# A change to a kernel

A Trainium2 kernel in raw Bass. Each change is traced through the code before it is run; then its result is given, and at the end why.

## The inputs

The reference program's inputs, by name, type and shape:

~~~text
x: float32 [2, 128, 64, 64]
L0_conv_qkv_w: float32 [2, 384, 128]
L0_conv_qkv_b: float32 [2, 384]
L0_conv_rpb: float32 [2, 4, 13, 13]
L0_conv_proj_w: float32 [2, 128, 128]
L0_conv_proj_b: float32 [2, 128]
L0_conv_ln_g: float32 [128]
L0_conv_ln_b: float32 [128]
L1_conv_w_qkv: float32 [384, 128]
L1_conv_w_kernel: float32 [36, 96]
L1_conv_b_kernel: float32 [36]
L1_conv_w_proj: float32 [128, 128]
L1_conv_alpha: float32 []
L1_conv_beta: float32 []
L2_attn_Wq: float32 [128, 128]
L2_attn_bq: float32 [128]
L2_attn_Wk: float32 [128, 128]
L2_attn_bk: float32 [128]
L2_attn_Wv: float32 [128, 128]
L2_attn_bv: float32 [128]
L2_ffn_sigma: float32 [16]
L2_ffn_phi: float32 [4096, 16]
L2_ffn_M_u: float32 [4, 3, 128, 128]
L2_ffn_M_phi_plus: float32 [4, 16, 128, 128]
L2_ffn_M_phi_minus: float32 [4, 16, 128, 128]
L2_ffn_log_weights: float32 [4]
L2_ffn_gumbel: float32 [4]
L3_attn_Wq: float32 [128, 128]
L3_attn_Wk: float32 [128, 128]
L3_attn_Wv: float32 [128, 128]
L3_ffn_router_w: float32 [128, 8]
L3_ffn_router_b: float32 [8]
L3_ffn_expert_w: float32 [8, 128, 128]
L3_ffn_expert_b: float32 [8, 128]
~~~

## The kernel

This version passes the check below. Parts that the changes do not touch are left out, as marked.

~~~python
from contextlib import ExitStack, contextmanager
import numpy as np
import concourse.bass as bass
from concourse import mybir
F32 = mybir.dt.float32
F32R = mybir.dt.float32r
ALU = mybir.AluOpType
ACT = mybir.ActivationFunctionType
AX = mybir.AxisListType
ds = bass.ds
B, C, H, W = 2, 128, 64, 64
L = H * W
# ... lines 13 to 16 left out
HEADS, HD = 4, 32
# ... lines 18 to 126 left out
def na_keys_values(nc, T, K_img, w, layer, b):
    Y = T["Y"]
    with ExitStack() as ctx:
# ... lines 130 to 135 left out
        with S.block() as block:
# ... lines 137 to 153 left out
            def _(e):
                for n in range(2 * NCH):
                    u, g = divmod(n, 2)
# ... lines 157 to 190 left out
def na_attend(nc, T, K_img, w, bias, layer, b):
# ... lines 192 to 195 left out
    NT = 2 * CT
    NU = NT * HEADS
    scale = -float(HD) ** -0.5
    with ExitStack() as ctx:
# ... lines 200 to 202 left out
        q_masked = sb("na_qm", [128, HEADS, 128])
        q_high, q_low = ([sb(f"na_q{p}{i}", [128, HEADS, 128], F32R) for i in range(2)] for p in "hl")
        s_sb = [sb(f"na_s{i}", [128, NKEY]) for i in range(2)]
        p_sb = [sb(f"na_p{i}", [128, NKEY]) for i in range(2)]
        pt_sb = [sb(f"na_pt{i}", [128, 3 * 128]) for i in range(2)]
        nmax = sb("na_nmax", [128, 2])
        rsum = sb("na_rsum", [128, NT, HEADS])
        rinv = sb("na_rinv", [128, NT, HEADS])
        o_sb = [sb(f"na_o{i}", [128, 128]) for i in range(2)]
        ot_sb = [sb(f"na_ot{i}", [128, 128]) for i in range(2)]
        psQ = pb("na_psQ", [128, CH])
        psS = [pb(f"na_psS{i}", [128, CH]) for i in range(2)]
        psT = [pb(f"na_psT{i}", [128, CH]) for i in range(2)]
        psO = [pb(f"na_psO{i}", [128, CH]) for i in range(2)]
        psF = pb("na_psF", [128, CH])
        S = Stage(nc, ctx, [("v_loaded", 2 * CT), "q_in_psum", "q_copied", "q_rounded", "q_masked",
                            "q_split", "s_in_psum", "s_biased",
                            "p_done", "pt_in_psum", "pt_copied", "o_in_psum", "rinv_done", "o_scaled",
                            "ot_in_psum", "ot_copied", "proj_in_psum", "y_written"])
        with S.block() as block:
            @block.vector
            def _(e):
                for i in range(2):
                    e.memset(psT[i][:, :], 0.0)
        def body(rows):
            with S.block() as block:
                @block.sync
                def _(e):
                    for t in range(NT):
                        _, k0, _ = rows[t // CT]
                        c0 = COLSTART[t % CT]
                        for j, (n, off) in enumerate(zip(KROWS, (0, 5, 10))):
                            e.dma_start(v_in[0:n * RC, t, j, :], Vrows[ds(b * H + (k0 + off), n), c0:c0 + RC, :])\
                                .then_inc(S["v_loaded"][t], 16)
                    for t in range(NT):
                        e.wait_ge(S["v_loaded"][t], 16 * 3)
                @block.tensor
                def _(e):
                    def queries(t):
                        q0 = b * H + rows[t // CT][0]
                        if t >= 1:
                            e.wait_ge(S["q_copied"], t)
                        for g in range(2):
                            mm = e.matmul(psQ[:, g * 128:(g + 1) * 128], w["q"][g][:, :],
                                          Yrows[:, ds(q0, QR), (t % CT) * QC:(t % CT + 1) * QC], start=True, stop=True)
                        mm.then_inc(S["q_in_psum"], 1)
                    def scores(n):
                        t, h = divmod(n, HEADS)
                        k0, c0 = rows[t // CT][1], COLSTART[t % CT]
                        e.wait_ge(S["q_split"], t + 1)
                        if n >= 2:
                            e.wait_ge(S["s_biased"], n - 1)
                        keys = Krows[h // 2][:, ds(k0, RR), c0:c0 + RC]
                        e.matmul(psS[n % 2][:, 0:NKEY], q_low[t % 2][:, h, :], keys, start=True, stop=False)
                        e.matmul(psS[n % 2][:, 0:NKEY], q_high[t % 2][:, h, :], keys, start=False, stop=True)\
                            .then_inc(S["s_in_psum"], 1)
                    def transposes(n):
                        e.wait_ge(S["p_done"], n + 1)
                        if n >= 2:
                            e.wait_ge(S["pt_copied"], n - 1)
                        for j in range(3):
                            k = KROWS[j] * RC
                            tr = e.transpose(psT[n % 2][0:k, j * 128:(j + 1) * 128],
                                             p_sb[n % 2][:, KOFF[j]:KOFF[j] + k], T["ident"][:, :])
                        tr.then_inc(S["pt_in_psum"], 1)
                    def values(n):
                        t, h = divmod(n, HEADS)
                        e.wait_ge(S["pt_copied"], n + 1)
                        if h == 0:
                            e.wait_ge(S["v_loaded"][t], 16 * 3)
                            if t >= 2:
                                e.wait_ge(S["o_scaled"], t - 1)
                        for j in range(3):
                            k = KROWS[j] * RC
                            mm = e.matmul(psO[t % 2][:, h * 128:(h + 1) * 128],
                                          pt_sb[n % 2][0:k, j * 128:(j + 1) * 128], v_in[0:k, t, j, :],
                                          start=(j == 0), stop=(j == 2))
                        mm.then_inc(S["o_in_psum"], 1)
                    def turn_output(t):
                        e.wait_ge(S["o_scaled"], t + 1)
                        if t >= 1:
                            e.wait_ge(S["y_written"], t)
                        e.transpose(psF[:, 0:128], o_sb[t % 2][:, :], T["ident"][:, :]).then_inc(S["ot_in_psum"], 1)
                    def project(t):
# ... lines 287 to 308 stand in the diff
                spread_out = lambda q: q[:, :, :].unsqueeze(2).to_broadcast([128, 2, 2, 128])
                mask = T["headmask"][:, :].rearrange("p (g h) -> p g h", g=2).unsqueeze(3).to_broadcast([128, 2, 2, 128])
                @block.gpsimd
                def _(e):
                    for t in range(NT):
                        e.wait_ge(S["q_copied"], t + 1)
                        if t >= 2:
                            e.wait_ge(S["s_in_psum"], HEADS * (t - 1))
                        e.tensor_tensor(per_head(q_high[t % 2]), spread_out(q_sb[t % 2]), mask, ALU.mult)\
                            .then_inc(S["q_rounded"], 1)
                        e.wait_ge(S["q_rounded"], t + 1)
                        e.wait_ge(S["q_masked"], t + 1)
                        e.tensor_tensor(q_low[t % 2][:, :, :], q_masked[:, :, :], q_high[t % 2][:, :, :], ALU.subtract)\
                            .then_inc(S["q_split"], 1)
                @block.vector
                def _(e):
                    def normalise(t):
                        e.wait_ge(S["p_done"], HEADS * (t + 1))
                        e.reciprocal(rinv[:, t, :], rsum[:, t, :]).then_inc(S["rinv_done"], 1)
                        e.wait_ge(S["rinv_done"], t + 1)
                        e.wait_ge(S["o_in_psum"], HEADS * (t + 1))
                        if t >= 2:
                            e.wait_ge(S["ot_in_psum"], t - 1)
                        own = bass.AP(psO[t % 2], 0, [[CH, 128], [128 + HD, HEADS], [1, HD]])
                        e.tensor_tensor(o_sb[t % 2][:, :].rearrange("p (h d) -> p h d", h=HEADS), own,
                                        rinv[:, t, :].unsqueeze(2).to_broadcast([128, HEADS, HD]), ALU.mult)\
                            .then_inc(S["o_scaled"], 1)
                    def mask_queries(t):
                        e.wait_ge(S["q_copied"], t + 1)
                        if t >= 1:
# ... lines 339 to 348 stand in the diff
                        if n >= 2:
                            e.wait_ge(S["p_done"], n - 1)
# ... lines 351 to 357 stand in the diff
                def _(e):
                    def queries(t):
                        e.wait_ge(S["q_in_psum"], t + 1)
                        if t >= 2:
                            e.wait_ge(S["q_split"], t - 1)
                        for g in range(2):
                            op = e.activation(q_sb[t % 2][:, g, :], psQ[:, g * 128:(g + 1) * 128], ACT.Identity,
                                              bias=w["bq"][:, g:g + 1], scale=scale)
                        op.then_inc(S["q_copied"], 1)
                    def copy_turned(n):
                        e.wait_ge(S["pt_in_psum"], n + 1)
                        if n >= 2:
                            e.wait_ge(S["o_in_psum"], n - 1)
                        e.activation(pt_sb[n % 2][:, :], psT[n % 2][:, 0:3 * 128], ACT.Copy).then_inc(S["pt_copied"], 1)
                    def copy_output(t):
                        e.wait_ge(S["ot_in_psum"], t + 1)
                        if t >= 2:
                            e.wait_ge(S["proj_in_psum"], t - 1)
                        e.activation(ot_sb[t % 2][:, :], psF[:, 0:128], ACT.Copy).then_inc(S["ot_copied"], 1)
                    def write(t):
                        e.wait_ge(S["proj_in_psum"], t + 1)
                        q0 = b * H + rows[t // CT][0]
# ... lines 380 to 402 stand in the diff
        body([(0, 0, 0), (H - QR, H - RR, 2)])
        with nc.Fori(0, (H // QR - 2) // 2) as r:
            q0 = r * (2 * QR) + QR
            body([(q0, q0 - KW // 2, 1), (q0 + QR, q0 + (QR - KW // 2), 1)])
def neighbourhood_attention(nc, T):
    for layer in range(2):
        with ExitStack() as ctx:
            sb, _ = allocator(nc, ctx, f"_{layer}")
            K_img = [sb(f"na_K{g}", [128, L], F32R) for g in range(2)]
            bias = sb("na_bias", [128, 9, HEADS, NKEY])
            w = {k: sb("na_w" + k, [128, 128]) for k in "vp"}
            for k in "qk":
                w[k] = [sb(f"na_w{k}{g}", [128, 128]) for g in range(2)]
            w["bv"] = sb("na_bv", [128, 128])
            for k, n in (("bq", 2), ("bk", 2), ("bp", 1)):
                w[k] = sb("na_" + k, [128, n])
            T["headmask"] = sb("na_headmask", [128, HEADS])
            msk = sb("na_msk", [128, 9, NKEY])
            S = Stage(nc, ctx, ["w_loaded", "bias_loaded", "bq_done"])
            with S.block() as block:
                @block.sync
                def _(e):
                    loads = [(w[k][:, :], T["na_w"][layer, 2 + i, :, :]) for i, k in enumerate("vp")]
                    loads += [(w[k][g][:, :], T["na_wqk"][layer, i, g, :, :]) for i, k in enumerate("qk") for g in range(2)]
                    loads += [(w[k][:, :], T["na_bqk"][layer, i, :, :]) for i, k in enumerate(("bq", "bk"))]
                    loads += [(w["bv"][:, :], T["na_b"][layer, 2, :].partition_broadcast(128)),
                              (w["bp"][:, :], T["na_b"][layer, 3, :].unsqueeze(1)),
                              (T["headmask"][:, :], T["c_headmask"])]
                    for dst, src in loads:
                        e.dma_start(dst, src).then_inc(S["w_loaded"], 16)
                    e.wait_ge(S["w_loaded"], 16 * len(loads))
                @block.scalar
                def _(e):
                    e.dma_start(msk[:, :, :], T["c_namask"]).then_inc(S["bias_loaded"], 16)
                    for k in range(9):
                        e.dma_start(bias[:, k, :, :], T["na_bias"][layer, k, :, :, :]).then_inc(S["bias_loaded"], 16)
                    e.wait_ge(S["bias_loaded"], 160)
                @block.vector
                def _(e):
                    e.wait_ge(S["w_loaded"], 176)
                    e.tensor_scalar(w["bq"][:, :], w["bq"][:, :], -float(HD) ** -0.5, None, ALU.mult)
                    e.wait_ge(S["bias_loaded"], 160)
                    for h in range(HEADS):
                        e.tensor_tensor(bias[:, :, h, :], msk[:, :, :], bias[:, :, h, :], ALU.subtract)
            with nc.Fori(0, B) as b:
                na_keys_values(nc, T, K_img, w, layer, b)
                na_attend(nc, T, K_img, w, bias, layer, b)
def layer_norm_tokens(nc, T, src, dst, tag, affine=None):
    X, U = T["X"], 4
    with ExitStack() as ctx:
        sb, pb = allocator(nc, ctx, "_" + tag)
        x_in = [sb(f"ln_x{u}", [128, CH]) for u in range(U)]
        stats = sb("ln_stats", [128, U, TPC, 6])
        mv = sb("ln_mv", [128, U, TPC, 2])
        sd = sb("ln_sd", [128, U, TPC])
        rstd = sb("ln_rstd", [128, U, TPC])
        z = [sb(f"ln_z{i}", [128, TPC, 128]) for i in range(2)]
        zg = [sb(f"ln_zg{i}", [128, CH]) for i in range(2)] if affine else None
        psA = [pb(f"ln_psA{i}", [128, TPC, 128]) for i in range(3)]
        psB = [pb(f"ln_psB{i}", [128, CH]) for i in range(2)]
        S = Stage(nc, ctx, ["x_staged", "xt_in_psum", "stats_done", "aggr_done", "sd_done", "rstd_done",
                            "z_done", "zt_in_psum", "z_out", "added"])
        def skewed(first, second):
            first(0)
            for u in range(U):
                if u + 1 < U:
                    first(u + 1)
                second(u)
        with nc.Fori(0, B) as b, nc.Fori(0, NCH // U) as half:
            at = lambda u: ds(b * L + half * (U * CH) + u * CH, CH)
            with S.block() as block:
                if affine:
                    @block.gpsimd
                    def _(e):
                        for u in range(U):
                            e.wait_ge(S["z_out"], u + 1)
                            e.tensor_tensor(X[:, at(u)], X[:, at(u)], zg[u % 2][:, :], ALU.add).then_inc(S["added"], 1)
                @block.tensor
                def _(e):
                    def to_tokens(u):
# ... lines 483 to 545 left out
def conv_attention(nc, T):
    X, Y = T["X"], T["Y"]
    KH = K2 * HEADS
    with ExitStack() as ctx:
# ... lines 550 to 615 left out
        mx, sm, ri = (sb(n, [128, TPC, HEADS]) for n in ("c3_mx", "c3_sm", "c3_ri"))
# ... lines 617 to 632 left out
        with nc.Fori(0, B) as b, nc.Fori(0, NCH // U) as half:
            with S.block() as block:
# ... lines 635 to 639 left out
                def multiply(e, at, ks, bufs, sem, used_before):
                    u, i = divmod(at, K2)
# ... lines 642 to 668 left out
                def _(e):
# ... lines 670 to 712 left out
                    def project(u):
                        e.wait_ge(S["acc_done"], (K2 - 1) * (u + 1))
                        if u >= 1:
                            e.wait_ge(S["x_added"], u)
                        e.matmul(psP[:, :], wproj[:, :], acc[u % 2][:, :], start=True, stop=True)\
                            .then_inc(S["proj_in_psum3"], 1)
# ... lines 719 to 721 left out
                    for u in range(U):
# ... lines 723 to 726 left out
                        project(u)
                @block.vector
                def _(e):
                    def soften(u):
# ... lines 731 to 734 left out
                        e.tensor_reduce(mx[:, :, :], lt.rearrange("p s (k h) -> p s h k", h=HEADS), AX.X, ALU.max)\
                            .then_inc(S["max_done"], 1)
                        e.wait_ge(S["max_done"], u + 1)
                        e.tensor_tensor(ex[:, :, :].rearrange("p s (k h) -> p s k h", h=HEADS),
                                        lt.rearrange("p s (k h) -> p s k h", h=HEADS),
                                        mx[:, :, :].unsqueeze(2).to_broadcast([128, TPC, K2, HEADS]), ALU.subtract)\
                            .then_inc(S["sub_done"], 1)
                        e.wait_ge(S["exp_done"], u + 1)
                        e.tensor_reduce(sm[:, :, :], ex[:, :, :].rearrange("p s (k h) -> p s h k", h=HEADS), AX.X, ALU.add)\
# ... lines 744 to 751 left out
                        e.tensor_tensor(attn[u % 2][:, :, 0:KH].rearrange("p s (k h) -> p s k h", h=HEADS),
                                        ex[:, :, :].rearrange("p s (k h) -> p s k h", h=HEADS),
                                        ri[:, :, :].unsqueeze(2).to_broadcast([128, TPC, K2, HEADS]), ALU.mult)\
# ... lines 755 to 762 left out
                    def weigh(u):
                        for k in range(K2):
# ... lines 765 to 767 left out
                            if n >= 3:
                                up, kp = divmod(n - 3, K2)
# ... lines 770 to 785 left out
                def _(e):
# ... lines 787 to 791 left out
                    def exponentials(u):
                        e.wait_ge(S["sub_done"], u + 1)
                        e.activation(ex[:, :, :], ex[:, :, :], ACT.Exp).then_inc(S["exp_done"], 1)
# ... lines 795 to 802 left out
                    exponentials(0)
                    for u in range(U):
# ... lines 805 to 807 left out
                        if u + 1 < U:
                            exponentials(u + 1)
# ... lines 810 to 977 left out
def spectral_inputs(nc, T, G):
    PC = 2048
    with ExitStack() as ctx:
# ... lines 981 to 990 left out
        with S.block() as block:
# ... lines 992 to 1018 left out
            def _(e):
                e.wait_ge(S["phi_loaded"], 32)
                for n in range(8 + NP * 4):
# ... lines 1022 to 1027 left out
                    else:
                        b, c = divmod(n - 8, NP * 2)
# ... lines 1030 to 1036 left out
            def _(e):
                for n in range(8 + NP * 4):
# ... lines 1039 to 1042 left out
                    else:
                        p, c = divmod(n - 8, 4)
# ... lines 1045 to 1049 left out
def spectral_slots(nc, T, G):
# ... lines 1051 to 1053 left out
    with ExitStack() as ctx:
# ... lines 1055 to 1084 left out
        def body(slot0, last):
            with S.block() as block:
# ... lines 1087 to 1121 left out
                def _(e):
                    for u in range(SPB):
                        e.wait_ge(S["u_split"], u + 1)
                        for kc in range(4):
                            for q in range(4):
                                b, pm = divmod(q, 2)
# ... lines 1128 to 1144 left out
                def v_part(part, n):
                    kc, q = divmod(n % NE, 4)
                    b, pm = divmod(q, 2)
# ... lines 1148 to 1180 left out
def spectral_inverse(nc, T):
    PC, NP = 2048, 8
    with ExitStack() as ctx:
# ... lines 1184 to 1189 left out
        with S.block() as block:
# ... lines 1191 to 1203 left out
            def _(e):
                e.dma_start(inv[:, :], T["c_inv"]).then_inc(S["inv_loaded"], 16)
                for n in range(0, 4 * NP, 2):
                    e.wait_ge(S["i_in_psum"], n + 1)
                    p, c = divmod(n, 4)
# ... lines 1209 to 1212 left out
            def _(e):
                for n in range(1, 4 * NP, 2):
                    e.wait_ge(S["i_in_psum"], n + 1)
                    p, c = divmod(n, 4)
# ... lines 1217 to 1220 left out
            def _(e):
                e.wait_ge(S["inv_loaded"], 16)
                for n in range(4 * NP):
                    p, c = divmod(n, 4)
# ... lines 1225 to 1306 left out
def causal_attention(nc, T):
    X, Y = T["X"], T["Y"]
    NT = L // 128
    scale = float(C) ** -0.5
    with ExitStack() as ctx:
# ... lines 1312 to 1335 left out
        with nc.Fori(0, B) as b:
# ... lines 1337 to 1371 left out
            with S.block() as block:
# ... lines 1373 to 1379 left out
                def _(e):
                    def scores(i):
                        for c in range(i // TPC + 1):
                            n = first[i] + c
                            if n >= 3:
                                e.wait_ge(S["s_copied"], n - 2)
                            e.matmul(psS[n % 3][:, 0:width(i, c)], q_all[:, i * 128:(i + 1) * 128],
                                     k_all[:, c * CH:c * CH + width(i, c)], start=True, stop=True).then_inc(S["s_in_psum_c"], 1)
# ... lines 1388 to 1412 left out
                    scores(0)
                    for i in range(NT):
                        if i + 1 < NT:
                            scores(i + 1)
# ... lines 1417 to 1471 left out
                def _(e):
                    def exponentials(i):
                        e.wait_ge(S["nmax_done"], i + 1)
                        row = s_sb[i % 2][:, 0:(i + 1) * 128]
                        e.activation(row, row, ACT.Exp, bias=nm[:, i:i + 1], accum_out=rs[:, i:i + 1]).then_inc(S["p_done_c"], 1)
                    exponentials(0)
                    for i in range(NT):
# ... lines 1479 to 1486 left out
                        if i + 1 < NT:
                            exponentials(i + 1)
def experts(nc, T):
    X, Y = T["X"], T["Y"]
    NT = 8
    DV = 4
    with ExitStack() as ctx:
# ... lines 1494 to 1523 left out
        with nc.Fori(0, B) as b, nc.Fori(0, L // (NT * 128)) as part:
            base = b * L + part * (NT * 128)
            with S.block() as block:
                @block.tensor
                def _(e):
# ... lines 1529 to 1547 left out
                    def combine(t):
                        h, j = divmod(t, TPC)
# ... lines 1550 to 1696 left out
def _constants():
# ... lines 1698 to 1700 left out
    c = {
# ... lines 1702 to 1704 left out
        "c_headmask": (p[:, None] // HD % 2 == np.arange(HEADS)[None, :] % 2).astype(f),
# ... lines 1706 to 1708 left out
    for k in range(K2):
        hsum[k, p, k * HEADS + p // HD] = 1.0
# ... lines 1711 to 1742 left out
def _lay_out(i):
# ... lines 1744 to 1753 left out
    rpb = f("L0_conv_rpb").reshape(2, HEADS, (2 * KW - 1) ** 2)
# ... lines 1755 to 1757 left out
    wk = f("L1_conv_w_kernel").reshape(HEADS, K2, 3 * C // HEADS)
    col = np.zeros((3 * C, 128), np.float32)
    ch = np.arange(3 * C)
    for k in range(K2):
        col[ch, k * HEADS + ch // 96] = wk[ch // 96, k, ch % 96]
    a["c3_wker"] = t(col.reshape(3, C, 128).transpose(1, 0, 2))
    bk = np.zeros((128, 1), np.float32)
    bk[:K2 * HEADS, 0] = f("L1_conv_b_kernel").reshape(HEADS, K2).T.reshape(-1)
# ... lines 1766 to 1800 left out
~~~

## The check

Each version is built for the chip and then run in the instruction-level simulator with its race detector on. The run must end, and the outputs must be finite and agree with the reference within bounds. A version can fail by a data race, a semaphore race, a deadlock, NaN or inf, wrong values, a read of memory that it has not written, or a refusal by the build. The simulator fills memory that was never written with NaN and refuses most reads of bytes that still belong to an earlier tile.

## Change 1, to the kernel above

~~~diff
--- before.py
+++ after.py
@@ -287,22 +287,25 @@
                         e.wait_ge(S["ot_copied"], t + 1)
                         e.matmul(psF[:, 128:256], w["p"][:, :], ot_sb[t % 2][:, :], start=True, stop=True)\
                             .then_inc(S["proj_in_psum"], 1)
-                    queries(0)
-                    scores(0)
+                    for t in range(2):
+                        queries(t)
+                    for n in range(2):
+                        scores(n)
                     for n in range(NU):
                         t, h = divmod(n, HEADS)
-                        if h == 0 and t + 1 < NT:
-                            queries(t + 1)
-                        if n + 1 < NU:
-                            scores(n + 1)
                         transposes(n)
+                        if n + 2 < NU:
+                            scores(n + 2)
                         if n >= 1:
                             values(n - 1)
-                        if t >= 1 and h == 2:
+                        if h == 1 and t >= 2:
+                            project(t - 2)
+                        if h == 2 and t + 2 < NT:
+                            queries(t + 2)
+                        if h == 3 and t >= 1:
                             turn_output(t - 1)
-                        if t >= 1 and h == 3:
-                            project(t - 1)
                     values(NU - 1)
+                    project(NT - 2)
                     turn_output(NT - 1)
                     project(NT - 1)
                 per_head = lambda q: q[:, :, :].rearrange("p (g h) q -> p g h q", g=2)
@@ -339,10 +342,11 @@
                             e.wait_ge(S["q_split"], t)
                         e.tensor_tensor(per_head(q_masked), spread_out(q_sb[t % 2]), mask, ALU.mult)\
                             .then_inc(S["q_masked"], 1)
-                    mask_queries(0)
+                    for t in range(2):
+                        mask_queries(t)
                     for n in range(NU):
                         t, h = divmod(n, HEADS)
-                        if h == 1 and t + 1 < NT:
+                        if h == 0 and t >= 1 and t + 1 < NT:
                             mask_queries(t + 1)
                         kind = 3 * rows[t // CT][2] + (0 if t % CT == 0 else 2 if t % CT == CT - 1 else 1)
                         e.wait_ge(S["s_in_psum"], n + 1)
@@ -351,7 +355,7 @@
                         e.tensor_tensor_reduce(out=s_sb[n % 2][:, :], in0=psS[n % 2][:, 0:NKEY],
                                                in1=bias[:, kind, h, :], scale=1.0, scalar=2 * BIG, op0=ALU.add,
                                                op1=ALU.min, accum_out=nmax[:, n % 2:n % 2 + 1]).then_inc(S["s_biased"], 1)
-                        if h == 1 and t >= 1:
+                        if h == 3 and t >= 1:
                             normalise(t - 1)
                     normalise(NT - 1)
                 @block.scalar
@@ -380,23 +384,28 @@
                         e.activation(Yrows[:, ds(q0, QR), (t % CT) * QC:(t % CT + 1) * QC],
                                      psF[:, 128:256].rearrange("p (r c) -> p r c", r=QR), ACT.Identity,
                                      bias=w["bp"][:, 0:1]).then_inc(S["y_written"], 1)
-                    queries(0)
-                    for n in range(NU):
+                    def exponentials(n):
                         t, h = divmod(n, HEADS)
-                        if h == 0 and t + 1 < NT:
-                            queries(t + 1)
                         e.wait_ge(S["s_biased"], n + 1)
                         if n >= 2:
                             e.wait_ge(S["pt_in_psum"], n - 1)
                         e.activation(p_sb[n % 2][:, :], s_sb[n % 2][:, :], ACT.Exp, scale=-1.0,
                                      bias=nmax[:, n % 2:n % 2 + 1], accum_out=rsum[:, t, h:h + 1]).then_inc(S["p_done"], 1)
-                        if n >= 1:
-                            copy_turned(n - 1)
-                        if t >= 1 and h == 3:
-                            copy_output(t - 1)
-                        if t >= 2 and h == 0:
+                    for t in range(2):
+                        queries(t)
+                    exponentials(0)
+                    for n in range(NU):
+                        t, h = divmod(n, HEADS)
+                        if n + 1 < NU:
+                            exponentials(n + 1)
+                        if h == 0 and t >= 2:
+                            copy_output(t - 2)
+                        copy_turned(n)
+                        if h == 2 and t >= 2:
                             write(t - 2)
-                    copy_turned(NU - 1)
+                        if h == 3 and t + 2 < NT:
+                            queries(t + 2)
+                    copy_output(NT - 2)
                     write(NT - 2)
                     copy_output(NT - 1)
                     write(NT - 1)
~~~

### Trace

1. The hunks in order.
- Tensor prologue and loop: `queries(0)`, `queries(1)`, `scores(0)`, `scores(1)` now come first. Each trip runs `transposes(n)`, `scores(n + 2)`, `values(n - 1)`, then `project(t - 2)` at h 1, `queries(t + 2)` at h 2 and `turn_output(t - 1)` at h 3. It touches psQ, psS, psT, psO, psF and their semaphores. The tail gains `project(NT - 2)`.
- Vector prologue: `mask_queries(0)` and `mask_queries(1)`. In the loop `mask_queries(t + 1)` moves from h 1 to h 0, for t >= 1 (q_masked, q_sb, waits on q_copied and q_split).
- Vector: `normalise(t - 1)` moves from h 1 to h 3 (psO, o_sb, rinv).
- Scalar: `exponentials(n)` becomes a function running one trip ahead. `queries(0..1)` come first and `queries(t + 2)` is at h 3. `copy_output(t - 2)` is at h 0 and `write(t - 2)` at h 2. The tail gains `copy_output(NT - 2)`.

2. Tensor, score slots. `scores(n)` waits `s_biased >= n - 1` for n >= 2, so `scores(2)`, issued in trip 0, needs only the first biased tile before it reuses psS[0]. `scores(1)` uses psS[1], which is fresh. `scores(n + 2)` in trip n needs s_biased n + 1, and `transposes(n)` just before it waits `p_done >= n + 1`. Exp n itself waited `s_biased >= n + 1`, so that wait is already met.

3. Tensor, psQ. Is the single bank overwritten early? `queries(1)` waits `q_copied >= 1`, which Scalar's `queries(0)` gives. In trip n = 2 (t = 0, h = 2) `queries(2)` waits `q_copied >= 2`, given by Scalar's prologue `queries(1)`. In trip 6, `queries(3)` waits `q_copied >= 3`, which is Scalar's `queries(2)`, placed in Scalar trip 3. The bank is protected in each case.

4. Tensor, psF. `turn_output(0)` comes at n = 7 and `project(0)` at n = 9, waiting `ot_copied >= 1`. `turn_output(1)` at n = 11 waits `y_written >= 1`. Scalar runs `copy_output(0)` in trip 8 and `write(0)` in trip 10, before anything that needs `turn_output(1)`. The psF accesses of the two engines alternate through ot_in_psum, ot_copied, proj_in_psum and y_written. In the tail, `project(NT - 2)` waits for ot_copied NT - 1, and Scalar's tail `copy_output(NT - 2)` supplies it. No bank conflict appears.

5. Vector prologue. `mask_queries(0)` waits `q_copied >= 1`. `mask_queries(1)` waits `q_copied >= 2` and `q_split >= 1`. GpSimd's t = 0 trip needs q_copied 1, q_rounded 1 and q_masked 1, all reachable, and gives q_split 1. Scalar's `queries(1)` needs q_in_psum 2, and Tensor's `queries(1)` needs q_copied 1. The start proceeds, with `mask_queries(1)` keeping q_masked until it has been split.

6. Vector loop, first trips. For n = 0 to 3, t = 0, so `t >= 1` is false and no mask call is made. The tensor_tensor_reduce instructions for n = 0, 1, 2, 3 wait `s_in_psum >= n + 1` and `p_done >= n - 1`, and they bring s_biased to 4.

7. Vector trip n = 4 (t = 1, h = 0). The line `if h == 0 and t >= 1 and t + 1 < NT:` calls `mask_queries(2)` before the reduce of trip 4. Its first line is `e.wait_ge(S["q_copied"], t + 1)`, here `q_copied >= 3`. So the fifth s_biased increment stands behind the third q_copied increment. Who gives the third q_copied?

8. Scalar. q_copied is incremented only in Scalar's `queries`. The prologue makes two increments. The third is `queries(2)`, from `if h == 3 and t + 2 < NT: queries(t + 2)` with t = 0, that is trip n = 3. But trip 3 opens with `if n + 1 < NU: exponentials(n + 1)`, which is `exponentials(4)`. Its first wait, `e.wait_ge(S["s_biased"], n + 1)`, is `s_biased >= 5`. That fifth increment is Vector's reduce of trip 4, which step 7 puts behind `q_copied >= 3`. Scalar cannot reach `queries(2)` until Vector passes, and Vector cannot pass until `queries(2)` has run.

9. Is there a way out of the cycle? Each engine runs its own instruction stream, and the Trainium skill states that ScalarE's and VectorE's queues are strict FIFO, so neither can skip a waiting instruction. Could another engine raise either semaphore? In the printed lines s_biased is incremented only by the reduce and q_copied only by Scalar's `queries`. In the old code the Vector mask sat at h 1 and Scalar's `queries(t + 1)` came at h 0 ahead of that trip's exp, so it was one step earlier than the need. The new order has lost that lead on both sides.

10. Does NT allow the trip? `t + 1 < NT` at t = 1 needs NT >= 3, and NT = 2 * CT. The value of CT is in left-out lines. The printed code distinguishes first, middle and last column tiles and indexes `COLSTART[t % CT]`. A query tile holds 128 queries, and `KROWS[j] * RC` must fit 128 partitions with offsets 0, 5, 10 in steps of five rows, so RC is at most about 25. A tile is therefore narrower than W = 64, and CT is at least 2, NT at least 4. The guard holds, and so does `t + 2 < NT` for t = 0.

11. Scalar, remaining slots. `exponentials(n + 1)` writes p_sb[(n + 1) % 2] after `pt_in_psum >= n`, which covers `transposes(n - 1)`, the last reader of that slot. `copy_turned(n)` waits o_in_psum n - 1, from `values(n - 2)` in Tensor trip n - 1. These hold without a further cycle.

12. Scalar `queries(t + 2)` waits `q_split >= t + 1`, and GpSimd raises q_split only after waiting q_masked, so both readers of q_sb[t % 2] are done. GpSimd's wait `s_in_psum >= HEADS * (t - 1)` still covers q_high and q_low. No race is found.

13. `normalise(t - 1)` at h 3 waits o_in_psum 4t, given by `values(4t - 1)` in Tensor trip 4t. `values(4t)` waits `o_scaled >= t - 1`, from the normalise in tile t - 1. psO is double, so reader and writer use different banks.

14. Weighing. One fault is found, and it holds on every schedule: in the first body, Vector at trip 4 waits for `q_copied >= 3` while Scalar at trip 3 waits for `s_biased >= 5`, each needing the other. Tensor then stalls in turn on `transposes(4)`, and GpSimd on q_copied 3. No race or wrong value is met before it. The forecast is a deadlock.

Verdict before the run: it deadlocks (chance of passing: 3 in 100).

### Result

The version deadlocked.

~~~text
DeadlockException: Deadlock detected!
simulate(): machine quiescent with 5 timeline(s) still parked — deadlock:
  Core 0: ACT waits for DVE, DVE waits for ACT.
  The program has branches, so an instruction said to be still to come may never run.
  Core 0: ACT is stuck at I-1515 (EventSemaphore, just before kernel.py:392): s_biased (Sem150) is 4 and must be >= 5. DVE I-19123 (ISA, kernel.py:355) adds 1 on each pass of its loop, and DVE is stuck in that loop at I-1342; 63 more instructions would add to it.
  Core 0: DVE is stuck at I-1342 (EventSemaphore, just before kernel.py:343): q_copied (Sem145) is 2 and must be >= 3. ACT I-1493 (Activation, kernel.py:368) adds 1 on each pass of its loop, and ACT is stuck in that loop at I-1515; 15 more instructions would add to it.
  Core 0: SP is stuck at I-1811 (EventSemaphore): barrier_Pool_Activation_PE_DVE_SP_release (Sem97) is 0 and must be >= 1. PL I-549 (EventSemaphore, just before kernel.py:50) adds 4 on each pass of its loop, and PL is stuck in that loop at I-1289; 69 more instructions would add to it.
  Core 0: PL is stuck at I-1289 (EventSemaphore, just before kernel.py:320): q_copied (Sem145) is 2 and must be >= 3. ACT I-1493 (Activation, kernel.py:368) adds 1 on each pass of its loop, and ACT is stuck in that loop at I-1515; 15 more instructions would add to it.
  Core 0: PE is stuck at I-818 (EventSemaphore, just before kernel.py:265): p_done (Sem151) is 4 and must be >= 5. ACT I-1498 (Activation, kernel.py:392) adds 1 on each pass of its loop, and ACT is stuck in that loop at I-1515; 63 more instructions would add to it.
~~~

## Trying a fix

Steps 7 and 8 found it: DVE I-1342 is the reported `q_copied` wait, at 2 of 3, and ACT I-1515 the `s_biased` wait, at 4 of 5. PE, PL and SP follow. Mask 2 must come after reduce 4, yet before reduce 6, ahead of `scores(8)`.

~~~diff
--- before.py
+++ after.py
@@ -347,5 +347,5 @@
                     for n in range(NU):
                         t, h = divmod(n, HEADS)
-                        if h == 0 and t >= 1 and t + 1 < NT:
+                        if h == 1 and t >= 1 and t + 1 < NT:
                             mask_queries(t + 1)
                         kind = 3 * rows[t // CT][2] + (0 if t % CT == 0 else 2 if t % CT == CT - 1 else 1)
~~~

Reduce 4t now precedes `mask_queries(t + 1)`, so Scalar passes `exponentials(4t)` and reaches `queries(t + 1)` in trip 4t - 1. The mask in trip 4t + 1 still precedes `scores(4t + 4)` of Tensor trip 4t + 2. No buffer or count changes. The psF chain and both tails were followed to the end without a second cycle; the remaining risk is a race the early stop hid. Chance of passing: 93 in 100.

The patched version passed the check.

The run confirms that the patch cures the fault; the patched version was not run on a chip. It gives up the mask's move from h 1 to h 0 and keeps the early prologue masks. "yet before reduce 6" is false: the code's limit is before reduce 8, whose `s_in_psum` 9 comes from `scores(8)`. Alternatively, Scalar's `queries(t + 2)` could precede `exponentials(n + 1)`.

## Why change 1 failed

The rule that decides the case comes from the code: on two in-order engines, two increments may not each stand behind the wait that the other is to meet. One alone may: in the patched version the third `q_copied` increment still stands behind Scalar's wait for `s_biased >= 5`. Before the change, Vector's mask at h 1 followed the reduce of h 0, and Scalar's `queries(t + 1)` ran ahead of that tile's first exponential.

A chip would hang too (not run): the Trainium skill lists unsatisfiable semaphore waits as a cause of hangs.

The trace in hindsight. The forecast of a deadlock was right, for the right cause. Steps 7 and 8 decided it, and step 14 also named the stalls of Tensor and GpSimd.

Step 6 is false in one detail: it has the reduces "for n = 0, 1, 2, 3" wait for `p_done >= n - 1`. The guard `if n >= 2:` gives that wait to n = 2 and 3 only; nothing depends on it.

Step 10 rested on left-out lines and an estimate of RC. The result settles its guard, since Vector did wait for the third `q_copied`. The counts 63 + 1 and 15 + 1 over two bodies likely mean NU = 32 and NT = 8.

The patched version passed, so no second fault stood behind the cycle in this check.

To carry over. When a software pipeline's order is changed on one or more in-order engines, follow the prologue, the first steady-state trips and the tail. For each wait whose place relative to other waits or increments has changed, check that the increment it needs does not stand, directly or through other engines, behind a wait for something that is issued only after the first wait on its own engine.
